# A change to a kernel

A Trainium2 kernel in raw Bass. Each change is traced through the code before it is run; then its result is given, and at the end why.

## The inputs

The reference program's inputs, by name, type and shape:

~~~text
x: float32 [4, 512, 512]
ctx_512: float32 [4, 512, 128]
L0_xattn_Wq: float32 [128, 128]
L0_xattn_Wk: float32 [128, 128]
L0_xattn_gamma_raw: float32 []
L0_ffn_w_gate: float32 [2048, 512]
L0_ffn_w_up: float32 [2048, 512]
L0_ffn_w_down: float32 [512, 2048]
L1_ffn_weight: bfloat16 [512, 512]
~~~

## The kernel

This version passes the check below. Parts that the changes do not touch are left out, as marked.

~~~python
from contextlib import ExitStack
import numpy as np
import concourse.bass as bass
import concourse.mybir as mybir
from concourse.alu_op_type import AluOpType as ALU
ACT = mybir.ActivationFunctionType
AX = mybir.AxisListType
F32, F16, BF16, I32 = mybir.dt.float32, mybir.dt.float16, mybir.dt.bfloat16, mybir.dt.int32
P = 128
B, S, D = 4, 512, 512
C = 128
I = 2048
NT = B * S // P
TB = S // P
KT = D // P
IT = I // P
KV, HD = 8, 16
G = 4
HEADS = KV * G
# ... lines 20 to 25 stand in the diff
SIM_SCALE = 1.0 / (np.sqrt(32.0) * 4)
PAIRS = ((0, 0), (0, 1), (1, 0), (0, 2), (2, 0), (1, 1))
KROWS = HD * len(PAIRS)
ROWS = KROWS + 3
VW = 32
def words(shape, dtype):
    n = 1
    for s in shape:
        n *= s
    return n * mybir.dt.size(dtype) // 4
class Arena:
    def __init__(self, tensor, start=0):
        self.tensor, self.at = tensor, start
    def take(self, shape, dtype=F32, parts=P):
        n = words(shape, dtype)
        piece = self.tensor[0:parts, self.at:self.at + n]
        self.at += n
        if dtype != F32:
            piece = piece.bitcast(dtype)
        names = "abcd"[:len(shape)]
        if len(shape) > 1:
            piece = piece.rearrange(f"p ({' '.join(names)}) -> p {' '.join(names)}",
                                    **{n: s for n, s in zip(names, shape)})
        return piece
def program(nc, x, ctx_in, wq, wk, gamma, w_gate, w_up, w_down, w_out, eye, had, out):
    with ExitStack() as stack:
        total = 53200
        mem = stack.enter_context(nc.sbuf_tensor("mem", [P, total], F32))
        ps = stack.enter_context(nc.psum_tensor("ps", [P, 8, 512], F32))
        a = Arena(mem)
        m = dict(
            X=a.take([NT, D]),
            CTX=a.take([NT, C]),
            EYE=a.take([P]), HAD=a.take([P]), ONES=a.take([P]),
# ... lines 60 to 62 left out
            GAM=a.take([4]),
            WM=a.take([4]),
            XM=a.take([NT]), XQS=a.take([NT]), GS=a.take([NT]), US=a.take([NT]),
            NHALF=a.take([NT]),
            KP=a.take([3, NT * P], BF16),
# ... lines 68 to 70 left out
        base = a.at
        m["QD"] = nc.dram_tensor("q_parts", (3, D, NT * P), BF16).ap()
        m["KD"] = nc.dram_tensor("k_parts", (3, C, NT * P), BF16).ap()
        prepare(nc, stack, mem, base, ps, m, x, ctx_in, wq, wk, gamma, w_gate, w_up, w_down, w_out, eye, had)
        ffn(nc, stack, mem, base, ps, m)
        attention(nc, stack, mem, base, ps, m)
        fp8_product(nc, stack, mem, base, ps, m, out)
def round_e4m3(v, y, t, mg, o):
    v.tensor_scalar(t.bitcast(I32), y.bitcast(I32), 0x7F800000, None, ALU.bitwise_and)
    v.drain()
    v.tensor_scalar(mg, t, 2.0 ** -6, 1.5 * 2.0 ** 20, ALU.max, ALU.mult)
    v.drain()
    v.tensor_tensor(t, y, mg, ALU.add)
    v.drain()
    return v.tensor_tensor(o, t, mg, ALU.subtract)
def prepare(nc, stack, mem, base, ps, m, x, ctx_in, wq, wk, gamma, w_gate, w_up, w_down, w_out, eye, had):
    sem = lambda n: stack.enter_context(nc.semaphore(n))
    a = Arena(mem, base)
    raw = [a.take([IT * D]) for _ in range(3)]
# ... lines 90 to 104 stand in the diff
    bad = a.take([2])
    BEST, PICK, IOTA = (a.take([NT, 9]) for _ in range(3))
    assert a.at <= base + 3 * IT * D
    a = Arena(mem, base + 3 * IT * D + words([KT, D], BF16))
    PART = a.take([3, 4])
# ... lines 110 to 137 stand in the diff
        NG = I * D // P // P // 8
        def dest(n, g):
            if n < 2:
                return dests[n][:, g // 2, (g % 2) * 1024:(g % 2) * 1024 + 1024]
# ... lines 142 to 147 stand in the diff
                    act.activation(m["WOT"].rearrange("p a b -> p (a b)"), raw[n][:, q * 2048:(q + 1) * 2048],
                                   ACT.Abs, accum_out=PART[:, n, q:q + 1])
                    ins = act.drain()
                ins.then_inc(act_sum, 1)
            for n in range(3):
                for g in range(1, NG, 2):
                    act.wait_ge(trn, n * NG + g + 1)
                    act.activation(dest(n, g), ps[:, 4 + g % 4, :].bitcast(BF16), ACT.Copy).then_inc(ev_a, 1)
        @block.gpsimd
# ... lines 157 to 170 stand in the diff
                for g in range(NG):
                    k = n * NG + g
                    if k >= 4:
                        pe.wait_ge(ev_a if g % 2 else ev_v, (k - 4) // 2 + 1)
                    o = ps[:, 4 + g % 4, :].bitcast(BF16)
                    for q in range(8):
                        if n < 2:
                            blk = T.rearrange("p (t h) -> p t h", t=IT)[:, (g % 2) * 8 + q, (g // 2) * P:(g // 2 + 1) * P]
                        else:
                            ft, ot = 2 * g + q // 4, q % 4
# ... lines 181 to 186 stand in the diff
            for k in range(KT):
                for o in range(KT):
                    ins = pe.transpose(ps[:, 4 + k // 2, :].bitcast(BF16)[:, (k % 2) * 512 + o * P:(k % 2) * 512 + (o + 1) * P],
                                       WO[:, o, k * P:(k + 1) * P], m["EYEB"])
# ... lines 191 to 199 stand in the diff
                v.tensor_scalar(m["WM"][:, n:n + 1], WSUM[:, n:n + 1], 1.0 / (I * D), EPS, ALU.mult, ALU.max)
                v.drain()
                v.reciprocal(WS[:, n:n + 1], m["WM"][:, n:n + 1])
                v.drain()
                v.tensor_scalar(raw[n], raw[n], WS[:, n:n + 1], 1.0, ALU.mult, ALU.min)
                v.drain()
# ... lines 206 to 234 stand in the diff
            sp.dma_start(WQ, wq).then_inc(gl, 16)
            sp.dma_start(WK, wk).then_inc(gl, 16)
            sp.wait_ge(gl, 32)
            sp.wait_ge(kp_ok, 1)
            sp.dma_start(m["KD"].rearrange("q c s -> c q s"), m["KP"]).then_inc(gl, 16)
            sp.wait_ge(gl, 48)
        @block.tensor
        def _(pe):
            pe.wait_ge(gl, 32)
            pe.transpose(ps[:, 0, 0:P], WQ, m["EYE"])
            pe.transpose(ps[:, 0, P:2 * P], WK, m["EYE"]).then_inc(wqt, 1)
            for b in range(B):
                for t in range(TB):
# ... lines 248 to 299 stand in the diff
            pool.tensor_tensor(rstd, var, m["NHALF"], ALU.pow).then_inc(rs_ok, 1)
            pool.wait_ge(bad_ok, 1)
# ... lines 302 to 316 stand in the diff
            v.memset(ib, 0)
            v.memset(ibit, -2 ** 31)
            with v.Fori(0, 32):
                v.drain()
                v.tensor_scalar(ic, ib, ibit[:, 0:1], None, ALU.bitwise_or)
                v.drain()
                v.tensor_scalar(iF, ic, -1, 31, ALU.bitwise_xor, ALU.arith_shift_right)
                v.drain()
# ... lines 325 to 328 left out
                for i in range(NT):
                    v.tensor_scalar(CMP[:, i, :], SIM[:, i, :], cbits[:, i:i + 1], 0.0, ALU.is_ge, ALU.add,
                                    accum_out=cnt[:, i:i + 1])
                    v.drain()
                v.tensor_scalar(iK, cnt, TOPK - 0.5, -1.0, ALU.is_ge, ALU.mult)
# ... lines 334 to 336 left out
                v.tensor_tensor(ib, ib, iK, ALU.bitwise_or)
                v.tensor_scalar(ibit, ibit, 1, None, ALU.logical_shift_right)
            v.drain()
            v.tensor_scalar(iF, ib, -1, 31, ALU.bitwise_xor, ALU.arith_shift_right)
            v.drain()
            v.tensor_scalar(iF, iF, -2 ** 31, None, ALU.bitwise_or)
            v.drain()
            v.tensor_tensor(icb, ib, iF, ALU.bitwise_xor)
# ... lines 345 to 392 stand in the diff
            v.tensor_scalar(dt, dev, -1.0, None, ALU.mult)
            v.memset(cold, TARGET)
            v.tensor_scalar(slo, dev, 1.0 / 600, None, ALU.mult)
# ... lines 396 to 405 stand in the diff
                v.drain()
                v.tensor_tensor(off2, off, off, ALU.mult)
                if k == COUNTS - 1:
                    break
                if k:
                    v.tensor_tensor(slope, dt, dc, ALU.mult)
                    v.tensor_tensor(dc2, dc, dc, ALU.mult)
# ... lines 413 to 426 left out
                v.tensor_copy(cold, cnt)
                v.drain()
                v.scalar_tensor_tensor(out=dt, in0=off2, scalar=20.0, in1=slope, op0=ALU.is_ge, op1=ALU.mult)
                v.drain()
                v.tensor_tensor(thr, thr, dt, ALU.add)
# ... lines 432 to 434 left out
            v.tensor_reduce(bad[:, 0:1], off2, AX.X, ALU.max).then_inc(bad_ok, 1)
            v.tensor_copy(BEST[:, :, 0], thr)
            v.tensor_scalar(rank, off, -1.0, TOPK - TARGET, ALU.mult, ALU.add)
            for i in range(NT):
                v.scalar_tensor_tensor(out=KR[:, i % 2, :], in0=CMP[:, i, :], scalar=-3e38, in1=SIM[:, i, :],
                                       op0=ALU.mult, op1=ALU.add)
                v.drain()
                v.max(BEST[:, i, 1:9], KR[:, i % 2, :])
            v.drain()
            v.wait_ge(iota_ok, 9)
            v.tensor_tensor(PICK, IOTA, rank.rearrange("p (a b) -> p a b", b=1).broadcast_to([P, NT, 9]), ALU.is_equal)
            v.drain()
            v.tensor_tensor(PICK, PICK, BEST, ALU.mult)
            v.drain()
            v.tensor_reduce(cbits, PICK, AX.X, ALU.add)
            v.drain()
# ... lines 451 to 478 stand in the diff
            v.reciprocal(t1, t0)
            v.tensor_scalar(m["GS"], t0, m["WM"][:, 0:1], 1.0 / QB, ALU.mult, ALU.mult)
            v.tensor_scalar(m["US"], t0, m["WM"][:, 1:2], 1.0 / (QB * np.sqrt(float(I))), ALU.mult, ALU.mult)
            v.drain()
            v.scalar_tensor_tensor(out=m["XQS"], in0=t1, scalar=QB, in1=rstd, op0=ALU.mult, op1=ALU.mult)
            v.drain()
            v.tensor_copy(m["XM"], mv[:, :, 0])
# ... lines 486 to 492 left out
def ffn(nc, stack, mem, base, ps, m):
    sem = lambda n: stack.enter_context(nc.semaphore(n))
    a = Arena(mem, base)
# ... lines 496 to 507 left out
    st, mv = a.take([6]), a.take([2])
    var, rstd, t0, t1 = (a.take([1]) for _ in range(4))
    YM = a.take([4])
    YS, C2 = a.take([1]), a.take([2])
    assert a.at <= mem.shape[1], a.at
    Gp, Up, Y, Dn, TA, TBk, TC = ps[:, 0, :], ps[:, 1, :], ps[:, 2:4, :], ps[:, 4, :], ps[:, 5, :], ps[:, 6, :], ps[:, 7, :]
    names = ("x_quantised", "x_transposed_ps", "x_transposed", "gate_in_psum", "up_in_psum", "silu_ready", "inner_ready",
             "sums_by_vector", "sums_by_pool", "sums_transposed_ps", "sums_transposed", "hadamard_in_psum", "hadamard_in_sbuf",
             "inner_scale", "inner_quantised", "inner_transposed_ps", "inner_transposed", "down_in_psum", "x_updated",
             "variance", "rstd", "normal_ready", "normal_transposed_ps", "part0_ready", "parts_ready",
             "scaled_x")
    (xq_ok, xt_ps, xt_ok, g_ps, u_ps, sg_ok, in_ok, hv_ok, hp_ok, zt_ps, zt_ok, y_ps, yc_ok,
     ys_ok, hq_ok, ht_ps, ht_ok, d_ps, x_ok, var_ok, rs_ok, n_ok, n_ps, q0_ok, q_ok, xs_ok) = (sem(n) for n in names)
    qd_ok = [sem(f"parts_stored_{n}") for n in range(2)]
    FS = 56
    def steps(eng, step):
        for i in range(TB):
            step(i, i, 0, [i >= lag for lag in range(5)])
        with eng.Fori(1, B) as b:
            for t in range(TB):
                step(b * TB + t, t, b, [True] * 5)
        for i in range(NT, NT + 4):
            step(i, i % TB, B, [i - lag < NT for lag in range(5)])
    with nc.Block() as block:
        @block.sync
        def _(sp):
            for h in range(NT // 2):
                sp.wait_ge(q_ok, 2 * (h + 1))
                for q in range(3):
                    sp.dma_start(m["QD"][q, :, h * 2 * P:(h + 1) * 2 * P].rearrange("(d p) s -> p d s", p=P),
                                 QP[:, h % 2, q, :, :]).then_inc(qd_ok[h % 2], 16)
            for n in range(2):
                sp.wait_ge(qd_ok[n], 48 * NT // 4)
        @block.scalar
        def _(act):
            def step(i, t, b, has):
                def quantise(c):
# ... lines 545 to 548 left out
                    act.activation(HQ[:, c, :], YC[:, c, :], ACT.Copy, bias=R32, scale=YS[:, 0:1]).then_inc(hq_ok, 1)
                if has[0]:
# ... lines 551 to 553 left out
                    act.activation(XQ, XS[:, t % 2, :], ACT.Copy, bias=R32).then_inc(xq_ok, 1)
                if has[3]:
                    quantise(0)
                for c in range(4):
                    if has[2]:
# ... lines 559 to 561 left out
                        act.activation(ZT[:, c % 2, :, :], TBk.rearrange("p (a b) -> p a b", a=4), ACT.Copy).then_inc(zt_ok, 1)
                    if has[0]:
# ... lines 564 to 566 left out
                        act.activation(SG[:, c % 2, :], Gp, ACT.Silu, scale=GC[:, t % 2:t % 2 + 1]).then_inc(sg_ok, 1)
                    if has[3] and c < 3:
                        quantise(c + 1)
                    if has[2]:
# ... lines 571 to 573 left out
                        act.activation(YC[:, c, :], Y[:, c % 2, :], ACT.Copy).then_inc(yc_ok, 1)
                    if has[4] and c == 1:
# ... lines 576 to 578 left out
                        act.activation(QP[:, t // 2, 0, :, t % 2 * P:(t % 2 + 1) * P], TC.rearrange("p (a b) -> p a b", a=KT),
                                       ACT.Copy).then_inc(q0_ok, 1)
            steps(act, step)
        @block.tensor
        def _(pe):
            def step(i, t, b, has):
# ... lines 585 to 591 left out
                if has[0]:
# ... lines 593 to 595 left out
                    for k in range(KT):
                        ins = pe.transpose(TC[:, k * P:(k + 1) * P], XQ[:, k * P:(k + 1) * P], m["EYE"])
                    ins.then_inc(xt_ps, 1)
                for c in range(4):
                    if has[2]:
# ... lines 601 to 605 left out
                        for q in range(4):
                            ins = pe.transpose(TBk[:, q * P:(q + 1) * P], H0[:, t % 2, 4 * c + q, :], m["EYE"])
                        ins.then_inc(zt_ps, 1)
                    if has[0]:
                        if c == 0:
                            pe.wait_ge(xt_ok, i + 1)
                        if after(i, 1) or c >= 1:
                            pe.wait_ge(sg_ok, 4 * i + c)
# ... lines 614 to 621 left out
                    if has[3]:
# ... lines 623 to 625 left out
                        for q in range(4):
                            ins = pe.transpose(TA[:, q * P:(q + 1) * P], HQ[:, c, q * P:(q + 1) * P], m["EYE"])
# ... lines 628 to 635 left out
                    if has[4] and c == 1:
# ... lines 637 to 641 left out
                        for k in range(KT):
                            ins = pe.transpose(TC[:, k * P:(k + 1) * P], XN[:, k * P:(k + 1) * P], m["EYE"])
                        ins.then_inc(n_ps, 1)
            steps(pe, step)
        def level(eng, lev, slot, lo, hi):
# ... lines 647 to 649 left out
            eng.tensor_tensor(d4[:, :, 0], s4[:, :, 0], s4[:, :, 1], ALU.add)
            eng.tensor_tensor(d4[:, :, 1], s4[:, :, 0], s4[:, :, 1], ALU.subtract)
            return eng.drain()
        @block.gpsimd
        def _(pool):
            def step(i, t, b, has):
# ... lines 656 to 658 left out
                if has[4]:
                    pool.wait_ge(var_ok, i - 3)
                    pool.tensor_tensor(rstd, var, m["NHALF"][:, 0:1], ALU.pow).then_inc(rs_ok, 1)
# ... lines 662 to 667 left out
        def _(v):
            def step(i, t, b, has):
                if has[0]:
                    if after(i, 2):
                        v.wait_ge(sg_ok, 4 * (i - 1))
                    v.tensor_scalar(XS[:, t % 2, :], tile(m["X"], i), column(m["XM"], i), column(m["XQS"], i),
                                    ALU.subtract, ALU.mult)
# ... lines 675 to 679 left out
                if has[4]:
                    X = tile(m["X"], i - 4)
                    v.wait_ge(d_ps, i - 3)
                    v.scalar_tensor_tensor(out=X, in0=Dn, scalar=C2[:, t % 2:t % 2 + 1], in1=X, op0=ALU.mult, op1=ALU.add).then_inc(x_ok, 1)
                    v.drain()
                    v.bn_stats(st, X)
                    v.drain()
                    v.bn_aggr(mv, st)
                    v.drain()
                    if after(i, 5):
                        v.wait_ge(rs_ok, i - 4)
                    v.tensor_scalar(var, mv[:, 1:2], EPS, None, ALU.add).then_inc(var_ok, 1)
                if has[0]:
# ... lines 693 to 695 left out
                    v.tensor_scalar(XQT[:, t % 2, :, :], TC.rearrange("p (a b) -> p a b", a=KT),
                                    -R32, QB - 1, ALU.add, ALU.min).then_inc(xt_ok, 1)
                for c in range(4):
# ... lines 699 to 702 left out
                    if has[0]:
                        v.wait_ge(sg_ok, 4 * i + c + 1)
# ... lines 705 to 709 left out
                    if has[4] and c == 0:
                        v.wait_ge(rs_ok, i - 3)
                        if after(i, 5):
                            v.wait_ge(n_ps, i - 4)
                        v.tensor_scalar(XN, X, mv[:, 0:1], rstd[:, 0:1], ALU.subtract, ALU.mult).then_inc(n_ok, 1)
                    if has[3]:
# ... lines 716 to 718 left out
                        v.tensor_scalar(HQT[:, 4 * c:4 * c + 4, :], TA.rearrange("p (a b) -> p a b", a=4),
                                        -R32, QB - 1, ALU.add, ALU.min).then_inc(ht_ok, 1)
                    if has[2]:
                        v.wait_ge(yc_ok, 4 * (i - 2) + c + 1)
                        v.tensor_reduce(YM[:, c:c + 1], YC[:, c, :], AX.X, ALU.max, apply_absolute_value=True)
                    if has[4] and c == 2:
                        slot, cols = t // 2, slice(t % 2 * P, (t % 2 + 1) * P)
# ... lines 726 to 728 left out
                        v.tensor_tensor(R, T, QP[:, slot, 0, :, cols], ALU.subtract)
# ... lines 730 to 732 left out
                        v.tensor_tensor(QP[:, slot, 2, :, cols], R, QP[:, slot, 1, :, cols], ALU.subtract)
                        v.drain().then_inc(q_ok, 1)
                if has[2]:
                    v.drain()
                    v.tensor_reduce(t0, YM, AX.X, ALU.max)
                    v.drain()
                    v.tensor_scalar(t0, t0, column(m["US"], i - 2), EPS, ALU.mult, ALU.max)
                    v.drain()
                    v.reciprocal(t1, t0)
                    v.tensor_scalar(C2[:, t % 2:t % 2 + 1], t0, m["WM"][:, 2:3], 1.0 / QB, ALU.mult, ALU.mult)
# ... lines 743 to 745 left out
                    v.tensor_scalar(YS, t1, column(m["US"], i - 2), QB, ALU.mult, ALU.mult).then_inc(ys_ok, 1)
            steps(v, step)
def attention(nc, stack, mem, base, ps, m):
    sem = lambda n: stack.enter_context(nc.semaphore(n))
    a = Arena(mem, base)
    PT = a.take([2 * TB, G, S])
    OT = a.take([S])
# ... lines 753 to 755 left out
    NR, ZR = (a.take([P], parts=TB * G) for _ in range(2))
    RC = a.take([TB, G])
    AV = a.take([TB, G, HD])
    XC = a.take([TB, S])
    st, mv = a.take([TB, 6]), a.take([TB, 2])
    var = a.take([TB])
    assert a.at <= mem.shape[1], a.at
    w = Arena(mem, 0)
    w.at = (NT * D + NT * C + 3 * P + P)
    QS = w.take([4, 2 * G, S], BF16)
    KS = w.take([4, 2, S], BF16)
    V = w.take([4, TB, 2, VW])
    SM = (ps[:, 0:2, :], ps[:, 2:4, :])
    ST = ps[:, 4:7, :]
    OUT = ps[:, 7, :]
    BANKS = ((0, 1, 2) * 5 + (1,))
    ld = [sem(f"stacks_loaded_{n}") for n in range(4)]
    sh_ok = [sem(f"shift_loaded_{n}") for n in range(2)]
# ... lines 774 to 776 left out
    (ones, kones, sm_ps, mx_ok, mt_ps, mt_ok, s_ok, st_ps, e_ok, pv_ok, o_ok, ot_ps, av_ok,
     x_ok, v_ok, var_ok, rs_ok) = (sem(n) for n in names)
# ... lines 779 to 783 left out
    NG = B * KV
    def steps(eng, step):
        for u in range(KV):
            step(u, u, 0, True, u >= 1, u >= 2, u >= 3)
        with eng.Fori(1, B) as b:
            for g in range(KV):
                step(b * KV + g, g, b, True, True, True, True)
        for u in range(NG, NG + 3):
            step(u, u % KV, B, False, u - 1 < NG, u - 2 < NG, True)
    with nc.Block() as block:
        @block.sync
        def _(sp):
            def load(pair, d, b):
                if after(pair, 4):
                    sp.wait_ge(st_ps, 32 * (pair - 3))
                for j, (qp, kp) in enumerate(PAIRS):
                    rows = slice(HD * j, HD * (j + 1))
                    for src, dst, w in ((m["QD"][qp], QS, 2 * G * HD), (m["KD"][kp], KS, 2 * HD)):
                        sp.dma_start(dst[rows, d, :, :], src[w * d:w * (d + 1), bass.ds(b * S, S)]
# ... lines 803 to 806 left out
            steps(sp, step)
        @block.gpsimd
        def _(pool):
# ... lines 810 to 813 left out
            def step(u, g, b, head, shift, main, quot):
# ... lines 815 to 821 left out
                if shift:
# ... lines 823 to 826 left out
                    pool.tensor_tensor(NM[:, k, 0, :], MN[:, k, :], ZR, ALU.add)
                    pool.drain()
                    pool.tensor_tensor(NR, MN[:, k, :], NM[:, k, 0, :], ALU.subtract)
                    pool.drain()
                    pool.tensor_tensor(NM[:, k, 1, :], NR, ZR, ALU.add)
                    pool.drain()
                    pool.tensor_tensor(NM[:, k, 2, :], NR, NM[:, k, 1, :], ALU.subtract).then_inc(s_ok, 1)
# ... lines 834 to 837 left out
                    pool.tensor_tensor(ZR[:, 0:1], ZR[:, 0:1], ZR[:, 0:1], ALU.add)
# ... lines 839 to 841 left out
                if quot:
# ... lines 843 to 845 left out
                    X = m["X"][:, bass.ds(bb * TB, TB), kv * G * HD:(kv + 1) * G * HD]
                    pool.tensor_tensor(X, X, AV.rearrange("p t j r -> p t (j r)"), ALU.add).then_inc(x_ok, 1)
                if fourth(g, b, head):
                    pool.wait_ge(var_ok, b)
                    pool.tensor_tensor(m["RSTD4"][:, bass.ds((b - 1) * TB, TB)], var, m["NHALF"][:, 0:TB], ALU.pow).then_inc(rs_ok, 1)
            steps(pool, step)
        @block.tensor
        def _(pe):
# ... lines 854 to 878 left out
            def values(w, g, b, t):
# ... lines 880 to 885 left out
                for j in range(G):
                    ins = pe.matmul(OUT[VW * j:VW * (j + 1), :], V[:, g // 2, t, g % 2, :], PT[:, g % 2 * TB + t, j, :],
                                    start=t == 0, stop=t == TB - 1, skip_group_check=True)
                ins.then_inc(pv_ok, 1)
            def step(u, g, b, head, shift, main, quot):
                late = lambda t: values(u - 3, (g - 3) % KV, b if g >= 3 else b - 1, t)
                for t in range(TB):
                    for j in range(G):
# ... lines 894 to 897 left out
                        if shift and t == 0 and j == 1:
                            pe.wait_ge(mx_ok, 8 * u)
                            pe.transpose(SM[use(g, 0) ^ 1][0:TB * G, 0, 0:P], MX[:, (g - 1) % 2, :, :].rearrange("p j t -> p (j t)"),
                                         m["EYE"]).then_inc(mt_ps, 1)
                        if quot and (t, j) in ((0, 1), (0, 3), (1, 1)):
                            late({(0, 1): 1, (0, 3): 2, (1, 1): 3}[t, j])
                    if quot and t == 2:
                        pe.wait_ge(o_ok, u - 2)
                        for q in range(TB):
                            ins = pe.transpose(OUT[:, q * P:(q + 1) * P], OT[:, q * P:(q + 1) * P], m["EYE"])
# ... lines 908 to 912 left out
        def _(act):
            def step(u, g, b, head, shift, main, quot):
                if main:
                    if after(u, 4):
                        act.wait_ge(pv_ok, 4 * (u - 3))
                    for n in range(16):
                        act.wait_ge(st_ps, 16 * (u - 2) + n + 1)
                        act.activation(PT[:, g % 2 * TB + n // G, n % G, :], ST[:, BANKS[n], :], ACT.Exp, scale=HD ** -0.5).then_inc(e_ok, 1)
# ... lines 921 to 924 left out
            def sums_out(u):
# ... lines 926 to 928 left out
                act.activation(OT, OUT, ACT.Copy).then_inc(o_ok, 1)
            steps(act, step)
        @block.vector
        def _(v):
            v.memset(KS[KROWS:ROWS, :, :, :], 1.0).then_inc(kones, 1)
            def step(u, g, b, head, shift, main, quot):
                for c in range(8):
                    if head:
# ... lines 937 to 939 left out
                        v.tensor_reduce(MX[:, g % 2, 2 * (c % 2):2 * (c % 2) + 2, c // 2:c // 2 + 1], SM[use(g, c)], AX.X, ALU.max,
# ... lines 941 to 954 left out
                if fourth(g, b, head):
                    v.wait_ge(x_ok, KV * b)
                    for t in range(TB):
                        v.bn_stats(st[:, t, :], tile(m["X"], (b - 1) * TB + t))
                    v.drain()
                    for t in range(TB):
                        v.bn_aggr(mv[:, t, :], st[:, t, :])
                    v.drain()
                    v.tensor_copy(m["MEAN4"][:, bass.ds((b - 1) * TB, TB)], mv[:, :, 0])
                    v.tensor_scalar(var, mv[:, :, 1], EPS, None, ALU.add).then_inc(var_ok, 1)
                    for t in range(TB):
                        v.tensor_scalar(XC[:, t, :], tile(m["X"], (b - 1) * TB + t), mv[:, t, 0:1], None, ALU.subtract)
                    v.drain()
                    v.tensor_reduce(m["AMAX"][:, bass.ds((b - 1) * TB, TB)], XC, AX.X, ALU.max, apply_absolute_value=True)
                    v.drain()
                    v.wait_ge(rs_ok, b)
            steps(v, step)
def fp8_product(nc, stack, mem, base, ps, m, out):
    sem = lambda n: stack.enter_context(nc.semaphore(n))
    a = Arena(mem, base)
    YV, T, MG = (a.take([2, D]) for _ in range(3))
# ... lines 976 to 978 left out
    AM, SC, BI, t0 = (a.take([NT]) for _ in range(4))
    A1, A2, SX, IX, SO = (a.take([1]) for _ in range(5))
    names = ("row_amax", "amax_of_all", "scales_ready", "scaled", "rounded", "rounded_transposed_ps", "rounded_transposed",
             "product_ps", "product_bf16", "result_ready", "stored")
    (am_ok, ax_ok, sc_ok, y_ok, r_ok, yt_ps, yt_ok, o_ps, o_ok, f_ok, stored) = (sem(n) for n in names)
    with nc.Block() as block:
        @block.gpsimd
        def _(pool):
# ... lines 987 to 989 left out
        def _(v):
            v.tensor_tensor(AM, m["AMAX"], m["RSTD4"], ALU.mult)
            v.drain()
            v.tensor_reduce(A1, AM, AX.X, ALU.max).then_inc(am_ok, 1)
# ... lines 994 to 1002 left out
            def finish(i):
                v.wait_ge(o_ok, i + 1)
                v.tensor_tensor(m["X"][:, i, :], m["X"][:, i, :], OB[:, i % 2, :], ALU.add).then_inc(f_ok, 1)
# ... lines 1006 to 1015 left out
        def _(act):
            act.wait_ge(sc_ok, 1)
            def tail(i):
# ... lines 1019 to 1021 left out
                act.activation(YT[:, i % 2, :, :], ps[:, i % 2, :].bitcast(BF16)[:, 0:D].rearrange("p (k s) -> p k s", k=KT),
                               ACT.Copy).then_inc(yt_ok, 1)
            def product(i):
# ... lines 1025 to 1027 left out
                act.activation(OB[:, i % 2, :], ps[:, 2 + i % 2, :], ACT.Copy, scale=SO[:, 0:1]).then_inc(o_ok, 1)
            for i in range(NT + 2):
                if i < NT:
                    if i >= 2:
                        act.wait_ge(r_ok, i - 1)
                    act.activation(YV[:, i % 2, :], m["X"][:, i, :], ACT.Identity, bias=BI[:, i:i + 1],
                                   scale=SC[:, i:i + 1]).then_inc(y_ok, 1)
# ... lines 1035 to 1039 left out
        def _(pe):
# ... lines 1041 to 1054 left out
        def _(sp):
            for i in range(NT):
                sp.wait_ge(f_ok, i + 1)
                sp.dma_start(out[i // TB, (i % TB) * P:(i % TB + 1) * P, :], m["X"][:, i, :]).then_inc(stored, 16)
            sp.wait_ge(stored, 16 * NT)
# ... lines 1060 to 1079 left out
~~~

## The check

Each version is built for the chip and then run in the instruction-level simulator with its race detector on. The run must end, and the outputs must be finite and agree with the reference within bounds. A version can fail by a data race, a semaphore race, a deadlock, NaN or inf, wrong values, a read of memory that it has not written, or a refusal by the build. The simulator fills memory that was never written with NaN and refuses most reads of bytes that still belong to an earlier tile.

## Change 1, to the kernel above

~~~diff
--- before.py
+++ after.py
@@ -20,6 +20,7 @@
 TOPK = int(S * 0.3)
 TARGET = TOPK - 4.0
 COUNTS = 6
+SHARED = NT // 2
 EPS = 1e-5
 R32 = 1.5 * 2.0 ** 23
 QB = 128.0
@@ -90,15 +91,16 @@
     WO = Arena(mem, base + 3 * IT * D).take([KT, D], BF16)
     a = Arena(mem, base)
     SIM = a.take([NT, S])
-    CT, QT, KTT = a.take([NT * P]), a.take([NT * P]), a.take([NT * P])
+    qk = Arena(mem, a.at)
+    CT, QT, KTT = qk.take([NT * P]), qk.take([NT * P]), qk.take([NT * P])
+    TH = a.take([NT, S])
     WQ, WK, WQT, WKT = a.take([P]), a.take([P]), a.take([P]), a.take([P])
-    TH = a.take([2, S])
+    at = a.at
     CMP = a.take([NT, S], BF16)
+    XH = Arena(mem, at).take([2, TB, S])
+    SGN = a.take([S])
     KR = a.take([2, S])
-    XH = a.take([S])
-    st = a.take([NT, 6])
-    mv = a.take([NT, 2])
-    var, rstd, t0, t1 = (a.take([NT]) for _ in range(4))
+    mxp, nmean, nthr, signs = (a.take([NT]) for _ in range(4))
     cnt, keep, cand, cbits, best, f0 = (a.take([NT]) for _ in range(6))
     bit = a.take([1])
     thr, dev, dt, dc, dc2, cold, slo, shi, off, off2, slope, rank = (a.take([NT]) for _ in range(12))
@@ -110,28 +112,42 @@
     WSUM = a.take([4])
     WS = a.take([4])
     AM = a.take([2])
+    st = a.take([NT, 6])
+    mv = a.take([NT, 2])
+    var, rstd, t0, t1 = (a.take([NT]) for _ in range(4))
+    assert a.at <= mem.shape[1]
     loaded, small, wload, late = sem("x_ctx_loaded"), sem("constants_loaded"), [sem(f"raw_weight{n}_loaded") for n in range(3)], sem("late_loads")
     act_sum, sum_ps, tern = sem("weight_sums"), sem("weight_sum_in_psum"), sem("ternary_ready")
     trn, ev_v, ev_a = sem("transposed"), sem("evacuated_by_vector"), sem("evacuated_by_scalar")
     pool_max, wo_max = sem("fp8_weight_amax_all"), sem("fp8_weight_amax")
+    var_ok, rs_ok, kp_ok, gam_ok, aff_ok = (sem(n) for n in ("variance_ready", "rstd_ready", "k_parts_ready", "gamma_tanh",
+                                                             "scale_shift_ready"))
+    def stats(v, X):
+        for i in range(NT):
+            v.bn_stats(st[:, i, :], X[:, i, :])
+        v.drain()
+        for i in range(NT):
+            v.bn_aggr(mv[:, i, :], st[:, i, :])
+        v.drain()
     with nc.Block() as block:
         @block.sync
         def _(sp):
             for t, src in ((m["EYE"], eye), (m["HAD"], had)):
                 sp.dma_start(t, src).then_inc(small, 16)
             sp.dma_start(m["GAM"][:, 0:1], gamma.partition_broadcast(P)).then_inc(small, 16)
-            sp.dma_start(WO, w_out.rearrange("(t p) h -> p t h", p=P)).then_inc(small, 16)
+            for b in range(B):
+                sp.dma_start(m["X"][:, b * TB:(b + 1) * TB, :],
+                             x[b].rearrange("(t p) d -> p t d", p=P)).then_inc(loaded, 16)
             for n, w in enumerate((w_gate, w_up)):
                 sp.dma_start(raw[n].rearrange("p (t h) -> p t h", t=IT),
                              w.rearrange("(t p) h -> p t h", p=P)).then_inc(wload[n], 16)
             sp.dma_start(raw[2].rearrange("p (t h) -> p t h", t=KT),
                          w_down.rearrange("(t p) h -> p t h", p=P)).then_inc(wload[2], 16)
+            sp.dma_start(WO, w_out.rearrange("(t p) h -> p t h", p=P)).then_inc(late, 16)
             for b in range(B):
-                sp.dma_start(m["X"][:, b * TB:(b + 1) * TB, :],
-                             x[b].rearrange("(t p) d -> p t d", p=P)).then_inc(loaded, 16)
                 sp.dma_start(m["CTX"][:, b * TB:(b + 1) * TB, :],
-                             ctx_in[b].rearrange("(t p) d -> p t d", p=P)).then_inc(loaded, 16)
-            sp.wait_ge(loaded, 16 * 2 * B)
+                             ctx_in[b].rearrange("(t p) d -> p t d", p=P)).then_inc(late, 16)
+            sp.wait_ge(late, 16 * (B + 1))
         terns = (m["WDT"].rearrange("p t o -> p (t o)"), raw[0].bitcast(BF16)[:, 0:I * D // P],
                  raw[1].bitcast(BF16)[:, 0:I * D // P])
         dests = (m["WGT"], m["WUT"], m["WDT"])
@@ -142,6 +158,8 @@
             return dests[n].rearrange("p t o -> p (t o)")[:, g * 1024:(g + 1) * 1024]
         @block.scalar
         def _(act):
+            act.wait_ge(small, 48)
+            act.activation(m["GAM"][:, 1:2], m["GAM"][:, 0:1], ACT.Tanh, scale=0.5).then_inc(gam_ok, 1)
             for n in range(3):
                 act.wait_ge(wload[n], 16)
                 for q in range(4):
@@ -157,14 +175,22 @@
         def _(pool):
             pool.memset(m["ONES"], 1.0).then_inc(small, 1)
             pool.memset(m["NHALF"], -0.5).then_inc(small, 1)
+            pool.wait_ge(small, 48 + 2)
+            pool.wait_ge(var_ok, 1)
+            pool.tensor_tensor(rstd, var, m["NHALF"], ALU.pow).then_inc(rs_ok, 1)
+            pool.wait_ge(aff_ok, 1)
+            for i in range(NT):
+                pool.tensor_scalar(m["X"][:, i, :], m["X"][:, i, :], t0[:, i:i + 1], t1[:, i:i + 1], ALU.mult, ALU.add)
             pool.wait_ge(wo_max, 1)
             pool.partition_all_reduce(AM[:, 1:2], AM[:, 0:1], P, bass.bass_isa.ReduceOp.max).then_inc(pool_max, 1)
         @block.tensor
         def _(pe):
-            for n in range(3):
+            pe.wait_ge(small, 48 + 2)
+            def total(n):
                 pe.wait_ge(act_sum, n + 1)
-                pe.wait_ge(small, 64 + 2)
                 pe.matmul(ps[:, n, 0:4], m["ONES"], PART[:, n, :], start=True, stop=True).then_inc(sum_ps, 1)
+            total(0)
+            total(1)
             for n in range(3):
                 pe.wait_ge(tern, n + 1)
                 T = terns[n]
@@ -181,6 +207,8 @@
                             blk = T.rearrange("p (t h) -> p t h", t=KT)[:, ot, ft * P:(ft + 1) * P]
                         ins = pe.transpose(o[:, q * P:(q + 1) * P], blk, m["EYEB"])
                     ins.then_inc(trn, 1)
+                if n == 0:
+                    total(2)
             pe.wait_ge(tern, 4)
             pe.wait_ge(ev_v, 3 * NG // 2)
             pe.wait_ge(ev_a, 3 * NG // 2)
@@ -191,9 +219,23 @@
             ins.then_inc(trn, 1)
         @block.vector
         def _(v):
-            v.wait_ge(small, 64 + 2)
+            v.wait_ge(small, 48 + 2)
             v.tensor_copy(m["EYEB"], m["EYE"])
-            for n in range(3):
+            v.wait_ge(loaded, 16 * B)
+            stats(v, m["X"])
+            v.tensor_scalar(var, mv[:, :, 1], EPS, None, ALU.add).then_inc(var_ok, 1)
+            v.wait_ge(gam_ok, 1)
+            g = m["GAM"]
+            v.tensor_scalar(g[:, 2:3], g[:, 1:2], 0.125, 0.125, ALU.mult, ALU.add)
+            v.tensor_scalar(g[:, 3:4], g[:, 1:2], -0.5, 0.5, ALU.mult, ALU.add)
+            v.drain()
+            v.wait_ge(rs_ok, 1)
+            v.tensor_scalar(t1, rstd, g[:, 3:4], None, ALU.mult)
+            v.drain()
+            v.tensor_scalar(t0, t1, 1.0, None, ALU.add)
+            v.scalar_tensor_tensor(out=t1, in0=mv[:, :, 0], scalar=-1.0, in1=t1, op0=ALU.mult, op1=ALU.mult)
+            v.drain().then_inc(aff_ok, 1)
+            def ternary(n):
                 v.wait_ge(sum_ps, n + 1)
                 v.tensor_reduce(WSUM[:, n:n + 1], ps[:, n, 0:4], AX.X, ALU.add)
                 v.drain()
@@ -206,29 +248,37 @@
                 v.tensor_scalar(raw[n], raw[n], -1.0, R32, ALU.max, ALU.add)
                 v.drain()
                 v.tensor_scalar(terns[n], raw[n], -R32, None, ALU.add).then_inc(tern, 1)
+            def evacuate(n):
                 for g in range(0, NG, 2):
                     v.wait_ge(trn, n * NG + g + 1)
                     v.tensor_copy(dest(n, g), ps[:, 4 + g % 4, :].bitcast(BF16)).then_inc(ev_v, 1)
+            ternary(0)
+            ternary(1)
+            evacuate(0)
+            ternary(2)
+            evacuate(1)
+            v.wait_ge(late, 16 * (B + 1))
             v.tensor_reduce(AM[:, 0:1], WO, AX.XY, ALU.max, apply_absolute_value=True).then_inc(wo_max, 1)
             v.wait_ge(pool_max, 1)
             v.tensor_scalar(m["WM"][:, 3:4], AM[:, 1:2], 1.0 / 448.0, 1e-12, ALU.mult, ALU.max)
             v.drain()
             v.reciprocal(WS[:, 3:4], m["WM"][:, 3:4])
             v.drain()
-            y, t, mg = raw[0][:, 0:2048], raw[0][:, 2048:4096], raw[0][:, 4096:6144]
-            v.wait_ge(trn, 3 * NG)
+            y, t, mg = raw[2][:, 0:2048], raw[2][:, 2048:4096], raw[2][:, 4096:6144]
             v.tensor_scalar(y, WO.rearrange("p t h -> p (t h)"), WS[:, 3:4], None, ALU.mult)
             v.drain()
             round_e4m3(v, y, t, mg, WO.rearrange("p t h -> p (t h)")).then_inc(tern, 1)
+            evacuate(2)
             v.wait_ge(trn, 3 * NG + 1)
             v.tensor_copy(m["WOT"].rearrange("p k o -> p (k o)"), ps[:, 4:6, :].rearrange("p a b -> p (a b)").bitcast(BF16))
             v.drain()
     gl, sim_ps, sim_ok, ctps, cts, qkps, qks = (sem(n) for n in ("wqk_loaded", "sim_in_psum", "sim_in_sbuf", "ctx_transposed_ps",
                                                       "ctx_transposed", "qk_in_psum", "qk_in_sbuf"))
-    wqt, th, thf, ab, atp, xup, gam_ok = (sem(n) for n in ("wqk_transposed", "tanh_ready", "half_sigmoid_ready", "masked_ready",
-                                                   "graph_transposed", "graph_added", "gamma_tanh"))
+    wqt, th, thf, ab, atp, xup = (sem(n) for n in ("wqk_transposed", "tanh_ready", "half_sigmoid_ready", "masked_ready",
+                                                   "graph_in_psum", "graph_added"))
+    thr_ok, sg_ok, xh_ok, nm_ok, xr_ok = (sem(n) for n in ("threshold_ready", "signs_summed", "deviation_ready", "mean_ready",
+                                                         "deviation_used"))
     iota_ok, bad_ok = sem("ranks_ready"), sem("worst_count_ready")
-    var_ok, rs_ok, kp_ok = sem("variance_ready"), sem("rstd_ready"), sem("k_parts_ready")
     with nc.Block() as block:
         @block.sync
         def _(sp):
@@ -248,52 +298,81 @@
                     ins = pe.transpose(ps[:, 4 + b, t * P:(t + 1) * P], m["CTX"][:, b * TB + t, :], m["EYE"])
                 ins.then_inc(ctps, 1)
             pe.wait_ge(wqt, 2)
+            def heads(b):
+                pe.wait_ge(cts, b + 1)
+                if b >= 2:
+                    pe.wait_ge(qks, 2 * (b - 1))
+                for n, w in enumerate((WQT, WKT)):
+                    pe.matmul(ps[:, 2 * (b % 2) + n, :], w, CT[:, b * S:(b + 1) * S], start=True, stop=True).then_inc(qkps, 1)
+            heads(0)
+            heads(1)
             for b in range(B):
-                pe.wait_ge(cts, b + 1)
-                if b:
-                    pe.wait_ge(qks, 2 * b)
-                pe.matmul(ps[:, 0, :], WQT, CT[:, b * S:(b + 1) * S], start=True, stop=True).then_inc(qkps, 1)
-                pe.matmul(ps[:, 1, :], WKT, CT[:, b * S:(b + 1) * S], start=True, stop=True).then_inc(qkps, 1)
-            for i in range(NT):
-                if i == 0:
-                    pe.wait_ge(qks, 2 * B)
-                    pe.wait_ge(cts, B)
-                if i >= 4:
-                    pe.wait_ge(sim_ok, i - 3)
-                b = i // TB
-                pe.matmul(ps[:, 4 + i % 4, :], QT[:, i * P:(i + 1) * P], KTT[:, b * S:(b + 1) * S],
-                          start=True, stop=True).then_inc(sim_ps, 1)
+                pe.wait_ge(qks, 2 * (b + 1))
+                pe.wait_ge(cts, B)
+                for i in range(b * TB, (b + 1) * TB):
+                    if i >= 4:
+                        pe.wait_ge(sim_ok, i - 3)
+                    pe.matmul(ps[:, 4 + i % 4, :], QT[:, i * P:(i + 1) * P], KTT[:, b * S:(b + 1) * S],
+                              start=True, stop=True).then_inc(sim_ps, 1)
+                if b + 2 < B:
+                    heads(b + 2)
             for i in range(NT):
                 b, t = i // TB, i % TB
                 pe.wait_ge(ab, TB * (b + 1))
                 if i >= 4:
                     pe.wait_ge(xup, i - 3)
+                pe.matmul(ps[:, i % 4, :], m["EYE"], SIM[:, i, :], start=True, stop=False, skip_group_check=True)
                 for u in range(TB):
-                    ins = pe.transpose(ps[:, i % 4, u * P:(u + 1) * P], SIM[:, b * TB + u, t * P:(t + 1) * P], m["EYE"])
+                    ins = pe.matmul(ps[:, i % 4, u * P:(u + 1) * P], SIM[:, b * TB + u, t * P:(t + 1) * P], m["EYE"],
+                                    start=False, stop=u == TB - 1, skip_group_check=True)
                 ins.then_inc(atp, 1)
         @block.scalar
         def _(act):
-            act.activation(m["GAM"][:, 1:2], m["GAM"][:, 0:1], ACT.Tanh, scale=0.5).then_inc(gam_ok, 1)
             for b in range(B):
                 act.wait_ge(ctps, b + 1)
                 act.activation(CT[:, b * S:(b + 1) * S], ps[:, 4 + b, :], ACT.Copy).then_inc(cts, 1)
+            def heads(b):
+                act.wait_ge(qkps, 2 * b + 1)
+                act.activation(QT[:, b * S:(b + 1) * S], ps[:, 2 * (b % 2), :], ACT.Copy, scale=float(SIM_SCALE)).then_inc(qks, 1)
+                act.wait_ge(qkps, 2 * b + 2)
+                act.activation(KTT[:, b * S:(b + 1) * S], ps[:, 2 * (b % 2) + 1, :], ACT.Copy).then_inc(qks, 1)
+            heads(0)
+            heads(1)
             for b in range(B):
-                act.wait_ge(qkps, 2 * b + 1)
-                act.activation(QT[:, b * S:(b + 1) * S], ps[:, 0, :], ACT.Copy, scale=float(SIM_SCALE)).then_inc(qks, 1)
-                act.wait_ge(qkps, 2 * b + 2)
-                act.activation(KTT[:, b * S:(b + 1) * S], ps[:, 1, :], ACT.Copy).then_inc(qks, 1)
+                for i in range(b * TB, (b + 1) * TB):
+                    act.wait_ge(sim_ps, i + 1)
+                    act.activation(SIM[:, i, :], ps[:, 4 + i % 4, :], ACT.Copy).then_inc(sim_ok, 1)
+                if b + 2 < B:
+                    heads(b + 2)
+            for k in range(COUNTS - 1):
+                act.wait_ge(thr_ok, k + 1)
+                for i in range(SHARED, NT):
+                    act.activation(SGN, SIM[:, i, :], ACT.Sign, bias=nthr[:, i:i + 1], accum_out=signs[:, i:i + 1])
+                    ins = act.drain()
+                ins.then_inc(sg_ok, 1)
+            act.wait_ge(sim_ok, NT)
+            act.wait_ge(kp_ok, 1)
             for i in range(NT):
-                act.wait_ge(sim_ps, i + 1)
-                act.activation(SIM[:, i, :], ps[:, 4 + i % 4, :], ACT.Copy).then_inc(sim_ok, 1)
+                act.activation(TH[:, i, :], SIM[:, i, :], ACT.Tanh, scale=0.5).then_inc(th, 1)
             for i in range(NT):
-                act.wait_ge(sim_ok, i + 1)
-                if i >= 2:
-                    act.wait_ge(ab, i - 1)
-                act.activation(TH[:, i % 2, :], SIM[:, i, :], ACT.Tanh, scale=0.5).then_inc(th, 1)
+                act.wait_ge(nm_ok, i // TB + 1)
+                if i >= 2 * TB:
+                    act.wait_ge(xr_ok, i // TB - 1)
+                act.activation(XH[:, i // TB % 2, i % TB, :], m["X"][:, i, :], ACT.Abs, bias=nmean[:, i:i + 1]).then_inc(xh_ok, 1)
         @block.gpsimd
         def _(pool):
-            pool.wait_ge(var_ok, 1)
-            pool.tensor_tensor(rstd, var, m["NHALF"], ALU.pow).then_inc(rs_ok, 1)
+            for b in range(B):
+                pool.wait_ge(cts, b + 1)
+                c, sl = CT[:, b * S:(b + 1) * S], slice(b * S, (b + 1) * S)
+                pool.tensor_scalar(m["KP"][:, 0, sl], c, 1.0, 0.0, ALU.mult, ALU.add)
+                pool.drain()
+                pool.tensor_tensor(KR[:, 0, :], c, m["KP"][:, 0, sl], ALU.subtract)
+                pool.drain()
+                pool.tensor_scalar(m["KP"][:, 1, sl], KR[:, 0, :], 1.0, 0.0, ALU.mult, ALU.add)
+                pool.drain()
+                pool.tensor_tensor(m["KP"][:, 2, sl], KR[:, 0, :], m["KP"][:, 1, sl], ALU.subtract)
+                ins = pool.drain()
+            ins.then_inc(kp_ok, 1)
             for j in range(9):
                 pool.memset(IOTA[:, :, j], float(j)).then_inc(iota_ok, 1)
             pool.wait_ge(var_ok, 2)
@@ -302,15 +381,10 @@
             pool.partition_all_reduce(bad[:, 1:2], bad[:, 0:1], P, bass.bass_isa.ReduceOp.max).then_inc(bad_ok, 1)
             for i in range(NT):
                 pool.wait_ge(th, i + 1)
-                pool.wait_ge(rs_ok, 2)
-                pool.tensor_scalar(TH[:, i % 2, :], TH[:, i % 2, :], m["GAM"][:, 2:3], m["GAM"][:, 2:3],
+                pool.tensor_scalar(TH[:, i, :], TH[:, i, :], m["GAM"][:, 2:3], m["GAM"][:, 2:3],
                                    ALU.mult, ALU.add).then_inc(thf, 1)
             pool.wait_ge(var_ok, 3)
             pool.tensor_tensor(rstd, var, m["NHALF"], ALU.pow).then_inc(rs_ok, 1)
-        def stats(v, i):
-            v.bn_stats(st[:, i, :], m["X"][:, i, :])
-            v.drain()
-            v.bn_aggr(mv[:, i, :], st[:, i, :])
         def radix_select(v):
             ib, ic, icb, iK, iF = (q.bitcast(I32) for q in (best, cand, cbits, keep, f0))
             ibit = bit.bitcast(I32)
@@ -345,48 +419,19 @@
             v.drain()
         @block.vector
         def _(v):
-            for i in range(NT):
-                stats(v, i)
-            v.drain()
-            v.tensor_scalar(var, mv[:, :, 1], EPS, None, ALU.add).then_inc(var_ok, 1)
             v.wait_ge(wqt, 1)
             v.tensor_copy(WQT, ps[:, 0, 0:P])
             v.tensor_copy(WKT, ps[:, 0, P:2 * P])
             v.drain().then_inc(wqt, 1)
-            for b in range(B):
-                v.wait_ge(cts, b + 1)
-                c, sl = CT[:, b * S:(b + 1) * S], slice(b * S, (b + 1) * S)
-                v.tensor_copy(m["KP"][:, 0, sl], c)
-                v.drain()
-                v.tensor_tensor(KR[:, 0, :], c, m["KP"][:, 0, sl], ALU.subtract)
-                v.drain()
-                v.tensor_copy(m["KP"][:, 1, sl], KR[:, 0, :])
-                v.drain()
-                v.tensor_tensor(m["KP"][:, 2, sl], KR[:, 0, :], m["KP"][:, 1, sl], ALU.subtract)
-                ins = v.drain()
-            ins.then_inc(kp_ok, 1)
-            v.wait_ge(gam_ok, 1)
-            g = m["GAM"]
-            v.tensor_scalar(g[:, 2:3], g[:, 1:2], 0.125, 0.125, ALU.mult, ALU.add)
-            v.tensor_scalar(g[:, 3:4], g[:, 1:2], -0.5, 0.5, ALU.mult, ALU.add)
-            v.wait_ge(rs_ok, 1)
-            v.drain().then_inc(rs_ok, 1)
-            v.tensor_scalar(t1, rstd, g[:, 3:4], None, ALU.mult)
-            v.drain()
-            v.tensor_scalar(t0, t1, 1.0, None, ALU.add)
-            v.scalar_tensor_tensor(out=t1, in0=mv[:, :, 0], scalar=-1.0, in1=t1, op0=ALU.mult, op1=ALU.mult)
-            v.drain()
             for i in range(NT):
-                v.tensor_scalar(m["X"][:, i, :], m["X"][:, i, :], t0[:, i:i + 1], t1[:, i:i + 1], ALU.mult, ALU.add)
-            v.wait_ge(sim_ok, NT)
-            for i in range(NT):
+                v.wait_ge(sim_ok, i + 1)
                 v.bn_stats(st[:, i, :], SIM[:, i, :])
             v.drain()
             for i in range(NT):
                 v.bn_aggr(mv[:, i, :], st[:, i, :])
             v.drain()
             v.tensor_scalar(var, mv[:, :, 1], 1e-30, None, ALU.add).then_inc(var_ok, 1)
-            v.wait_ge(rs_ok, 3)
+            v.wait_ge(rs_ok, 2)
             v.tensor_tensor(dev, var, rstd, ALU.mult)
             v.drain()
             v.scalar_tensor_tensor(out=thr, in0=dev, scalar=0.528, in1=mv[:, :, 0], op0=ALU.mult, op1=ALU.add)
@@ -396,10 +441,17 @@
             v.tensor_scalar(shi, dev, 1.0 / 40, None, ALU.mult)
             v.drain()
             for k in range(COUNTS):
-                for i in range(NT):
+                own = NT if k == COUNTS - 1 else SHARED
+                if own < NT:
+                    v.tensor_scalar(nthr, thr, -1.0, None, ALU.mult).then_inc(thr_ok, 1)
+                for i in range(own):
                     v.tensor_scalar(CMP[:, i, :], SIM[:, i, :], thr[:, i:i + 1], 0.0, ALU.is_ge, ALU.add,
                                     accum_out=cnt[:, i:i + 1])
                 v.drain()
+                if own < NT:
+                    v.wait_ge(sg_ok, k + 1)
+                    v.tensor_scalar(cnt[:, own:NT], signs[:, own:NT], 0.5, S / 2.0, ALU.mult, ALU.add)
+                    v.drain()
                 v.tensor_scalar(off, cnt, -TARGET, None, ALU.add)
                 if k:
                     v.tensor_tensor(dc, cnt, cold, ALU.subtract)
@@ -451,28 +503,43 @@
             v.wait_ge(bad_ok, 2)
             with v.If(v.value_load(bad[0:1, 1:2].bitcast(I32)) > int(np.float32(20.0).view(np.int32))):
                 radix_select(v)
-            for i in range(NT):
-                v.wait_ge(thf, i + 1)
-                v.scalar_tensor_tensor(out=SIM[:, i, :], in0=SIM[:, i, :], scalar=cbits[:, i:i + 1],
-                                       in1=TH[:, i % 2, :], op0=ALU.is_ge, op1=ALU.mult).then_inc(ab, 1)
-            for i in range(NT):
-                v.wait_ge(ab, i + 1)
-                v.tensor_tensor(m["X"][:, i, :], m["X"][:, i, :], SIM[:, i, :], ALU.add)
-                v.wait_ge(atp, i + 1)
-                v.drain()
-                v.tensor_tensor(m["X"][:, i, :], m["X"][:, i, :], ps[:, i % 4, :], ALU.add).then_inc(xup, 1)
-            v.drain()
-            for i in range(NT):
-                stats(v, i)
-            v.drain()
-            v.tensor_scalar(var, mv[:, :, 1], EPS, None, ALU.add).then_inc(var_ok, 1)
-            for i in range(NT):
-                v.tensor_scalar(XH, m["X"][:, i, :], mv[:, i, 0:1], None, ALU.subtract)
-                v.drain()
-                v.tensor_reduce(t0[:, i:i + 1], XH, AX.X, ALU.max, apply_absolute_value=True)
-                v.drain()
-            v.wait_ge(rs_ok, 4)
-            v.tensor_tensor(t0, t0, rstd, ALU.mult)
+            def masked(b):
+                for i in range(b * TB, (b + 1) * TB):
+                    v.wait_ge(thf, i + 1)
+                    v.scalar_tensor_tensor(out=SIM[:, i, :], in0=SIM[:, i, :], scalar=cbits[:, i:i + 1],
+                                           in1=TH[:, i, :], op0=ALU.is_ge, op1=ALU.mult).then_inc(ab, 1)
+            def add(b):
+                for i in range(b * TB, (b + 1) * TB):
+                    v.wait_ge(atp, i + 1)
+                    v.tensor_tensor(m["X"][:, i, :], m["X"][:, i, :], ps[:, i % 4, :], ALU.add).then_inc(xup, 1)
+                v.drain()
+                for i in range(b * TB, (b + 1) * TB):
+                    v.bn_stats(st[:, i, :], m["X"][:, i, :])
+                v.drain()
+                for i in range(b * TB, (b + 1) * TB):
+                    v.bn_aggr(mv[:, i, :], st[:, i, :])
+                v.drain()
+                v.tensor_scalar(nmean[:, b * TB:(b + 1) * TB], mv[:, b * TB:(b + 1) * TB, 0], -1.0, None, ALU.mult).then_inc(nm_ok, 1)
+                if b == B - 1:
+                    v.tensor_scalar(var, mv[:, :, 1], EPS, None, ALU.add).then_inc(var_ok, 1)
+            def deviation(b):
+                v.wait_ge(xh_ok, TB * (b + 1))
+                v.tensor_reduce(mxp[:, b * TB:(b + 1) * TB], XH[:, b % 2, :, :], AX.X, ALU.max).then_inc(xr_ok, 1)
+            masked(0)
+            masked(1)
+            add(0)
+            masked(2)
+            deviation(0)
+            add(1)
+            masked(3)
+            deviation(1)
+            add(2)
+            deviation(2)
+            add(3)
+            deviation(3)
+            v.drain()
+            v.wait_ge(rs_ok, 3)
+            v.tensor_tensor(t0, mxp, rstd, ALU.mult)
             v.drain()
             v.tensor_scalar(t0, t0, EPS, None, ALU.max)
             v.drain()
~~~

### Trace

1. The diff, in order.
- Constants: adds `SHARED = NT // 2` = 8.
- Layout: CT/QT/KTT now overlay TH, which becomes `[NT, S]`. XH `[2, TB, S]` overlays CMP. SGN, mxp, nmean, nthr and signs are new; st, mv, var, rstd, t0, t1 move behind AM.
- First block, sync: X goes on `loaded`; w_out and CTX go on `late`; `small` loses one DMA.
- First block, scalar: Tanh of gamma after `small` 48.
- First block, gpsimd: rstd, and scale/shift of X.
- First block, tensor/vector: `total(n)`, `ternary(n)` and `evacuate(n)` are reordered; the scratch becomes raw[2].
- Second block, tensor: `heads(b)` on banks 0-3, similarity on 4-7, graph sum by matmul.
- Second block, scalar: Sign counts, all Tanhs, Abs. Second block, gpsimd: K parts. Second block, vector: `masked`, `add`, `deviation`.

2. Space. In the second arena: SIM 8192, TH 8192, WQ..WKT 512, CMP 4096, SGN 512, KR 1024, four columns 64, six 96, bit 1, twelve 192, bad 2, BEST/PICK/IOTA 432. The sum is 23315 words against 24576. XH is 2·4·512 = 4096 words, exactly CMP's. CT+QT+KTT is 6144, inside TH's 8192. The tail grows by 96+32+64 = 192 words, 768 bytes. The total depends on lines 60-62 and 68-70, which are left out. With the weights sized by their use (three of 4096 words, WOT 1024), an estimate lands near 53,000 to 53,100 of 53,200 words, so it appears to fit.

3. The `small` semaphore. Increments: EYE +16, HAD +16, GAM +16, and `pool.memset(m["ONES"], 1.0).then_inc(small, 1)` and the NHALF memset, +1 each. The total is 50. Tensor, vector and gpsimd wait for `48 + 2`, the total, so nothing is ambiguous there. The scalar engine waits `act.wait_ge(small, 48)`, then reads `m["GAM"][:, 0:1]`. Can 48 be reached before GAM has landed? The memsets are ordered with no DMA. The Trainium skill's DMA page says each participating engine posts a +1, so the count climbs in ones, and an intermediate value does not tell which bytes have landed. With both memsets done, 46 of the 48 DMA increments meet the wait, and the two missing may be GAM's. With the memsets late, the 48 DMA increments meet it. Different sets of increments satisfy this wait, and one set leaves GAM incomplete. In the old code every printed wait on `small` was for its total, 64 + 2.

4. Does anything else close step 3? The Tanh is the first scalar instruction; no earlier wait on that engine covers GAM. `gam_ok` comes after it. If a DMA's 16 were counted as a single step, 2+32 = 34 would be short of 48 and all three DMAs would be needed, so the data would be safe. The finding stands on the per-engine account.

5. First-block affine path. Vector raises var_ok to 1, pool writes rstd and raises rs_ok to 1, vector computes t1, t0, t1 and `v.drain().then_inc(aff_ok, 1)`. Pool waits aff_ok before X. The GAM columns 2 and 3 are written before that drain, so pool's later read of `m["GAM"][:, 2:3]` is covered although the old rs_ok wait is gone. Is pool's X write ordered with vector's `add`? Pool drains during the K parts, then raises rs_ok to 2, which vector waits for. Ordered.

6. rs_ok and var_ok counts. The removed vector increment of rs_ok leaves pool's three: 1 in the first block, 2 after var_ok 2, 3 after var_ok 3. Vector waits 1, 2, 3. They agree.

7. Weight pipeline, NG = 8. PE does total(0), total(1), transposes of n=0, total(2), n=1, n=2. Vector does ternary(0), ternary(1), evacuate(0), ternary(2), evacuate(1). Ternary(2) needs sum_ps 3, which follows n=0's transposes, which need only evacuate(0). n=1 beyond four groups needs evacuate(1), which follows ternary(2). n=2 needs tern 3, then evacuate(2), placed after the WO rounding. No cycle. Ternary(1) writes raw[0] after ternary(0) consumed it; ternary(2) writes raw[1]; the scratch raw[2] is last read by ternary(2), with drains between, and PE reads terns[2] in raw[1]. WDT is rewritten only after n=0's transposes. This holds.

8. Heads and similarity. heads(0) uses banks 0, 1 after wqt 2; heads(1) uses 2, 3; heads(2) reuses 0, 1 after `qks` 2, heads(3) after 4. Similarity i=0 writes bank 4 after cts 4; i=4 waits sim_ok 1; i=15 waits sim_ok 12. Scalar copies tiles 0-3, then runs heads(2), then tiles 4-7. PE at b=2 waits qks 6, met by heads(2). Every wait is for earlier work.

9. Overlays. Tanh writes TH over CT/QT/KTT after `sim_ok` NT (all matmuls on QT/KTT done) and `kp_ok` (pool's CT reads drained). Vector's later KR writes follow rs_ok 2, hence pool's drains. XH over CMP follows nm_ok, which vector raises after its last CMP read.

10. Sign counts. `nthr` is written for k=0..4; scalar counts tiles 8-15; vector waits sg_ok k+1 before reading signs and before the next nthr. 0.5·signs + 256 gives the count, a tie apart. At k=5 own = 16, so CMP and cnt are complete and exact. All five thr_ok increments are consumed.

11. Graph sum. The first matmul adds SIM_i over the bank with start=True; four more add transposed blocks onto set bits. Tile 4 waits xup 1 for bank 0. Vector runs masked(0), masked(1), add(0), masked(2), deviation(0): atp 4 needs ab 4, xh_ok 4 needs nm_ok 1. Abs at b=2 waits xr_ok 1, at b=3 xr_ok 2; both precede on vector. No cycle.

12. Weighing. Layout, banks, slot reuse and order all trace clean. The one fault is `act.wait_ge(small, 48)` on a semaphore whose total is 50 and whose +1s from gpsimd are unordered with the DMAs: a partial wait that different increments can meet. It sits at the kernel's start, before any other suspect. The forecast is a semaphore race; a pass remains possible if each DMA's sixteen is treated as one step and the order of the rest is disregarded.

Verdict before the run: it fails with a semaphore race (chance of passing: 30 in 100).

### Result

The version failed with a semaphore race.

~~~text
SemaphoreRace: Activation (I-71) waits for semaphore $101 constants_loaded >= 48, which can be met part-way through Pool (I-125) (incremented it to 1), SP (I-52) (incremented it to 17), Pool (I-126) (incremented it to 18), SP (I-53) (incremented it to 34), SP (I-54) (incremented it to 50): on hardware the wait may pass before all of it has landed.
~~~

## Trying a fix

Step 3 already found this: I-71 is the scalar engine's wait for 48, Pool's I-125 and I-126 are the two memsets, and SP's I-52 to I-54 the three DMAs that end at 50. The repair waits for that total; no other printed `small` wait is partial.

~~~diff
--- before.py
+++ after.py
@@ -159,5 +159,5 @@
         @block.scalar
         def _(act):
-            act.wait_ge(small, 48)
+            act.wait_ge(small, 48 + 2)
             act.activation(m["GAM"][:, 1:2], m["GAM"][:, 0:1], ACT.Tanh, scale=0.5).then_inc(gam_ok, 1)
             for n in range(3):
~~~

At 50 every increment of `constants_loaded` is counted, so GAM has landed before the Tanh reads it. Pool raises its two counts before its first wait, and SP starts the three DMAs without waiting, so no cycle arises. No count or space total changes. The remaining risk is a fault hidden behind the first, in the reordered weight pipeline, the overlays or the values of the sign counts; the trace's steps 5 to 11 make a pass likely. Chance of passing: 85 in 100.

The patched version passed the check.

The run confirms the patch: the check passes, though the patched version was not run on a chip. It cures the fault. The scalar engine now also waits for gpsimd's two memsets, whose results its Tanh does not read; that small extra order comes from sharing `small` with them, and no part of the change is given up. The printed code shows no other place to mend.

## Why change 1 failed

The rule comes from the Trainium skill's DMA page: each participating engine posts its own +1, and an intermediate value does not tell which bytes have landed. On a chip the Tanh could read `m["GAM"][:, 0:1]` on partitions whose share has not arrived and spoil the gamma columns derived from it. Before the change the Tanh stood in the second block, after the first one's full-total waits.

The trace in hindsight. Step 3 decided it, and the patched version's pass bears it out. Recounted: the printed pieces of step 2 sum to 23315 and the tail growth to 192 words; step 8's wait values hold. Step 2's total near 53,000 rested on left-out lines and a guess at weight sizes; the message, coming from a built program, and the pass settle that it fits. The pass also settles for the simulator the order of the ternary stages, the overlays and the graph sum. Step 4's doubt about counting a DMA as one step is answered by the DMA page's rule of one +1 per engine. Step 7's claim that the transposes of n=0 "need only evacuate(0)" is too narrow: they also wait for `tern` 1, and groups 5 and 7 wait for `ev_a`, which the scalar engine raises after its three weight sums. Those sums wait only for the weight loads and, through the scalar engine's first wait, for `small`, so still no cycle arises. No second fault showed.

To carry over. When a change adds a wait on a semaphore that several DMAs or engines raise, add up every increment except those ordered after the wait or after the increments that it counts, and check that the wait asks for that whole sum, not for the DMAs' share of it.
